# A change to a kernel

A Trainium2 kernel in raw Bass. Each change is traced through the code before it is run; then its result is given, and at the end why.

## The kernel

This version passes the check below. Parts that the changes do not touch are left out, as marked.

~~~python
import numpy as np
import concourse.bass as bass
from concourse import mybir
from contextlib import ExitStack
F32 = mybir.dt.float32
F32R = mybir.dt.float32r
I32 = mybir.dt.int32
U32 = mybir.dt.uint32
ACT = mybir.ActivationFunctionType
ALU = mybir.AluOpType
AX = mybir.AxisListType
P = 128
D = 1024
KT = D // P
BATCH, SEQ = 2, 1024
T = BATCH * SEQ
NT = 512
CHUNKS = T // NT
PAD = 1
def cols(X, c, shift=0):
    per = SEQ // NT
    at = PAD + (c % per) * NT + shift
    return X[:, :, c // per, at:at + NT]
class Stage:
    used = []
    def __init__(self, nc, name):
        self.nc, self.name, self.ctx, self.sems = nc, name, ExitStack(), []
# ... lines 28 to 33 left out
    def sb(self, name, shape, dt=F32):
        return self.ctx.enter_context(self.nc.sbuf_tensor(f"{self.name}_{name}", shape, dt))
    def ps(self, name, shape):
        return self.ctx.enter_context(self.nc.psum_tensor(f"{self.name}_{name}", shape, F32))
    def sem(self, name):
        self.sems.append(self.nc.alloc_semaphore(f"{self.name}_{name}"))
        return self.sems[-1]
# ... lines 41 to 44 left out
class Chain:
    def __init__(self, eng, sem):
        self.eng, self.sem, self.n = eng, sem, 0
    def link(self, ins):
        self.n += 1
        ins.then_inc(self.sem, 1)
        self.eng.wait_ge(self.sem, self.n)
class LayerNorm:
# ... lines 53 to 59 stand in the diff
        self.halved = s.sem("ln_halved")
        self.summed = s.sem("ln_summed")
        self.mean = s.sem("ln_mean")
        self.centred = s.sem("ln_centred")
        self.squared = s.sem("ln_squared")
        self.sqsummed = s.sem("ln_sqsummed")
# ... lines 66 to 71 stand in the diff
        return [slice(q * w, (q + 1) * w) for q in range(n)]
# ... lines 73 to 88 stand in the diff
        g.tensor_tensor(a, z[:, 0:2], z[:, 2:4], ALU.add).then_inc(self.halved, 1)
        g.wait_ge(z_ok, i * KT + 8)
        g.tensor_tensor(b, z[:, 4:6], z[:, 6:8], ALU.add).then_inc(self.halved, 1)
        g.wait_ge(self.halved, 4 * i + 2)
        g.tensor_tensor(a, a, b, ALU.add).then_inc(self.summed, 1)
    def g_sqsums(self, g, i):
        sq = self.sq
        g.wait_ge(self.squared, self.PARTS * i + 1)
        g.tensor_tensor(sq[:, 0:2], sq[:, 0:2], sq[:, 2:4], ALU.add).then_inc(self.halved, 1)
        g.wait_ge(self.squared, self.PARTS * i + 2)
        g.tensor_tensor(sq[:, 4:6], sq[:, 4:6], sq[:, 6:8], ALU.add).then_inc(self.halved, 1)
        g.wait_ge(self.halved, 4 * i + 4)
        g.tensor_tensor(sq[:, 0:2], sq[:, 0:2], sq[:, 4:6], ALU.add).then_inc(self.sqsummed, 1)
    def t_mean(self, t, i):
# ... lines 103 to 105 left out
        t.matmul(self.stats[:, 0, :], self.K.mean_w[:, :], self.part[:, 0], start=True, stop=False)
        t.matmul(self.stats[:, 0, :], self.K.mean_w[:, :], self.part[:, 1], start=False, stop=True).then_inc(self.mean, 1)
    def t_var(self, t, i):
        t.wait_ge(self.sqsummed, i + 1)
        if i:
            t.wait_ge(self.done, i)
        t.matmul(self.stats[:, 1, :], self.K.mean_w[:, :], self.sq[:, 0], start=True, stop=False)
        t.matmul(self.stats[:, 1, :], self.K.mean_w[:, :], self.sq[:, 1], start=False, stop=True).then_inc(self.var, 1)
    def t_mean_tile(self, t, m, z_ok):
        i = CHUNKS - 1
# ... lines 116 to 122 stand in the diff
        i = CHUNKS - 1
        t.wait_ge(self.done, i)
        for q, ks in enumerate(self.parts(i)):
            t.wait_ge(self.squared, self.PARTS * i + q + 1)
            for k in range(ks.start, ks.stop):
                last = t.matmul(self.stats[:, 1, :], self.K.mean_w[:, :], self.sq[:, k], start=k == 0, stop=k == KT - 1)
        last.then_inc(self.var, 1)
    def a_square(self, a, i):
        if i:
# ... lines 132 to 138 stand in the diff
class Consts:
    def __init__(self, nc, ctx):
        sb = lambda n, s: ctx.enter_context(nc.sbuf_tensor(n, s, F32))
        self.X = sb("state", [P, KT, BATCH, PAD + SEQ + PAD])
        self.mean_w = sb("mean_w", [P, P])
        self.eps = sb("eps", [P, 1])
        self.eps6 = sb("eps6", [P, 1])
        self.ident = sb("ident", [P, P])
        self.one = sb("one", [P, 1])
        self.out_stored = ctx.enter_context(nc.semaphore("out_stored"))
        with nc.semaphore("const_set") as set_, nc.Block() as block:
            @block.vector
            def _(v):
                v.memset(self.mean_w[:, :], 1.0 / D)
# ... lines 153 to 155 left out
                for b in range(BATCH):
                    v.memset(self.X[:, :, b, 0:PAD], 0.0)
                    v.memset(self.X[:, :, b, PAD + SEQ:], 0.0)
            @block.gpsimd
            def _(g):
                g.memset(self.ident[:, :], 0.0).then_inc(set_, 1)
                g.wait_ge(set_, 1)
                g.affine_select(out=self.ident[:, :], in_=self.ident[:, :], compare_op=ALU.not_equal,
                                fill=1.0, base=0, pattern=[[-1, P]], channel_multiplier=1)
ACC = 4
class DenseLN:
    NZ = 2
    MEAN_AT, VAR_AT = 0, 3
    CENTRE_AT, SCALE_AT = 0, 4
    TILE_SUMS_AT = {5: (0, 1, 2), 6: (3, 4), 7: (5, 6)}
    def __init__(self, s, K, acc=ACC):
        self.s, self.K, self.ln, self.ACC = s, K, LayerNorm(s, K, self.NZ), acc
        self.acc = s.ps("acc", [P, acc, NT])
        self.acc_ready = s.sem("acc_ready")
        self.acc_free = s.sem("acc_free")
        self.v_order = s.sem("v_order")
    def t_before(self, t, i): pass
    def v_before(self, v, i): pass
    def a_before(self, a, i): pass
    def t_after(self, t, i, m): pass
    def v_after(self, v, i, m): pass
    def a_after(self, a, i): pass
    def t_start(self, t): pass
    def v_start(self, v): pass
    def a_start(self, a): pass
# ... lines 186 to 195 left out
    def tensor(self, t):
        self.t_start(t)
        for i in range(CHUNKS):
            self.t_before(t, i)
            for m in range(KT):
                n = i * KT + m
                if n >= self.ACC:
                    t.wait_ge(self.acc_free, n - self.ACC + 1)
                self.t_tile(t, i, m, self.acc[:, n % self.ACC, :]).then_inc(self.acc_ready, 1)
                self.t_stats(t, n)
                if i == CHUNKS - 1:
                    for k in self.TILE_SUMS_AT.get(m, ()):
                        self.ln.t_mean_tile(t, k, self.acc_free)
                self.t_after(t, i, m)
        for n in range(CHUNKS * KT, (CHUNKS + 1) * KT):
            self.t_stats(t, n)
        self.ln.t_mean_tile(t, KT - 1, self.acc_free)
        self.ln.t_var_last(t)
    def v_stats(self, v, n):
        i = self.due(n, self.CENTRE_AT)
        if i is not None:
            self.ln.v_centre(v, i)
        i = self.due(n, self.SCALE_AT)
        if i is not None:
            self.ln.v_scale(v, i, self.link, cols(self.K.X, i))
    def vector(self, v):
        self.link = Chain(v, self.v_order).link
        self.v_start(v)
        for i in range(CHUNKS):
            self.v_before(v, i)
# ... lines 226 to 234 stand in the diff
        for n in range(CHUNKS * KT, (CHUNKS + 1) * KT):
            self.v_stats(v, n)
        self.ln.v_centre(v, CHUNKS - 1)
        self.ln.v_scale(v, CHUNKS - 1, self.link, cols(self.K.X, CHUNKS - 1))
    def gpsimd(self, g): pass
    def run(self, nc):
        with nc.Block() as block:
# ... lines 242 to 245 left out
            def _(g):
                self.gpsimd(g)
                for i in range(CHUNKS - 1):
                    self.ln.g_sums(g, i, self.acc_free)
                    self.ln.g_sqsums(g, i)
# ... lines 251 to 259 left out
    def scalar(self, a):
        self.a_start(a)
        for i in range(CHUNKS):
            self.a_before(a, i)
            if i:
                self.ln.a_square(a, i - 1)
                self.ln.a_std(a, i - 1)
            self.a_after(a, i)
        self.ln.a_square(a, CHUNKS - 1)
        self.ln.a_std(a, CHUNKS - 1)
class ThinLN(DenseLN):
    NZ = 3
    MEAN_AT, VAR_AT = 3, 8
    CENTRE_AT, SCALE_AT = 3, 9
HEADS, HE = 8, 16
HD = HEADS * HE
# ... lines 276 to 280 left out
class L0Attn:
    def __init__(self, nc, K, w):
        self.nc, self.K, self.w = nc, K, w
    def project(self, s, o):
        nc, K, w = self.nc, self.K, self.w
        W = s.sb("W", [P, KT, 3 * HD])
# ... lines 287 to 289 left out
        acc = s.ps("acc", [P, 4, NT])
        vacc = s.ps("vacc", [P, 2, NT])
        idx_in, b_in = s.sem("idx_in"), s.sem("b_in")
        idx2_ok = s.sem("idx2_ok")
        w_in = [s.sem(f"w_in{k}") for k in range(KT)]
        x_in = [[s.sem(f"x_in{k}_{b_}") for b_ in range(BATCH)] for k in range(KT)]
        acc_ready, hi_ok, lo_ok = s.sem("acc_ready"), s.sem("hi_ok"), s.sem("lo_ok")
        v_ready, v_ok = s.sem("v_ready"), s.sem("v_ok")
        with nc.Block() as block:
            @block.sync
            def _(e):
                e.dma_start(idx[:, :], w["perm"]).then_inc(idx_in, 16)
                e.dma_start(b[:, :], w["qk_b"]).then_inc(b_in, 16)
# ... lines 303 to 314 left out
            def _(v):
                v.wait_ge(idx_in, 16)
                for b_ in range(BATCH):
                    v.tensor_scalar(idx2[:, :, b_], idx[:, :], float(BATCH), float(b_), ALU.mult, ALU.add).then_inc(idx2_ok, 1)
# ... lines 319 to 362 left out
    def attend(self, s, o):
        nc, K, w = self.nc, self.K, self.w
# ... lines 365 to 370 left out
        Kk = s.sb("K", [P, G, SEQ], F32R)
# ... lines 372 to 391 left out
        with nc.Block() as block:
# ... lines 393 to 473 left out
            def _(t):
                t.wait_ge(sel_ok, 2)
                for n, (b, g) in enumerate(steps):
                    for c in range(NST):
                        h = g * G + c // 2
                        at = b * SEQ + (c % 2) * NT
# ... lines 480 to 534 left out
class L0Out(ThinLN):
    def __init__(self, s, K, w, oT):
        super().__init__(s, K)
        self.w, self.oT = w, oT
        self.idx = s.sb("idx", [P, KT], I32)
        self.rows = s.sb("rows", [P, KT, GROUPS * P + 1])
        self.W = s.sb("W", [P, GROUPS, D])
        self.tp = s.ps("tp", [P, 2, NT])
        self.idx_in = s.sem("idx_in")
        self.rows_in = [s.sem(f"rows_in{k}") for k in range(KT)]
        self.turned = s.sem("turned")
        self.w_ok = s.sem("w_ok")
# ... lines 547 to 553 left out
    def t_start(self, t):
        for k in range(KT):
            t.wait_ge(self.rows_in[k], 16)
            for g in range(GROUPS):
                n = k * GROUPS + g
                if n >= 2:
                    t.wait_ge(self.w_ok, n - 1)
                t.transpose(self.tp[:, n % 2, 0:P], self.rows[:, k, g * P:(g + 1) * P], self.K.ident[:, :]).then_inc(self.turned, 1)
        t.wait_ge(self.w_ok, KT * GROUPS)
    def a_start(self, a):
        for k in range(KT):
            for g in range(GROUPS):
                n = k * GROUPS + g
                a.wait_ge(self.turned, n + 1)
                a.activation(self.W[:, g, k * P:(k + 1) * P], self.tp[:, n % 2, 0:P], ACT.Copy).then_inc(self.w_ok, 1)
    def v_start(self, v):
        for k in range(KT):
            v.wait_ge(self.rows_in[k], 16)
# ... lines 572 to 575 left out
    def v_tile(self, v, i, m, acc, z, x):
        return v.scalar_tensor_tensor(z, acc, self.rows[:, m, GROUPS * P:], x, ALU.add, ALU.add)
# ... lines 578 to 583 left out
            o.hi = s1.sb("hi", [P, 2, T], F32R)
            o.lo = s1.sb("lo", [P, 2, T], F32R)
# ... lines 586 to 604 left out
class L0Ffn(DenseLN):
    H, DH, M = 16, 64, 256
    MT = M // P
    def __init__(self, s, K, w):
        super().__init__(s, K, acc=2)
        self.w = w
        self.up = s.sb("up", [P, KT, 2, self.M])
        self.down = s.sb("down", [P, self.H, self.MT, self.DH])
        self.g = s.sb("g", [P, 2, 2, self.MT, NT])
        self.ups = s.ps("ups", [P, 2, self.MT, NT])
        self.zeroed = s.sem("zeroed")
        self.up_in = s.sem("up_in")
        self.down_in = s.sem("down_in")
        self.up_ready = s.sem("up_ready")
        self.g_ok = s.sem("g_ok")
# ... lines 620 to 636 left out
    def t_start(self, t):
        t.wait_ge(self.zeroed, 2)
        t.wait_ge(self.up_in, 32)
        self.t_up(t, 0)
        t.wait_ge(self.down_in, 16)
# ... lines 642 to 651 left out
    def v_tile(self, v, i, m, acc, z, x):
        return v.tensor_tensor(z, acc, x, ALU.add)
    def scalar(self, a):
        for n in range(CHUNKS * KT):
            i, m = divmod(n, KT)
            for j in range(2):
                a.wait_ge(self.up_ready, 2 * n + j + 1)
                if n >= 2:
                    a.wait_ge(self.acc_ready, n - 1)
                a.activation(self.g[:, n % 2, j], self.ups[:, j], ACT.Gelu).then_inc(self.g_ok, 1)
            if i and m == 2:
                self.ln.a_square(a, i - 1)
            if i and m == 4:
                self.ln.a_std(a, i - 1)
        self.ln.a_square(a, CHUNKS - 1)
        self.ln.a_std(a, CHUNKS - 1)
def unpermute(nc, K, w, scratch):
    with Stage(nc, "unperm") as s:
# ... lines 670 to 674 left out
        with nc.Block() as block:
# ... lines 676 to 688 left out
            def _(e):
                e.dma_start(idx[:, :], w["perm"]).then_inc(idx_in, 16)
                rows = scratch.rearrange("(k p b) t -> b p k t", p=P, b=BATCH)
# ... lines 692 to 695 left out
def l0_ffn(nc, K, w):
    with Stage(nc, "l0ffn") as s:
        L0Ffn(s, K, w).run(nc)
    scratch = nc.dram_tensor("l0_state_rows", (D * BATCH, SEQ), F32, kind="Internal").ap()
# ... lines 700 to 707 left out
BLK = 128
UNIT = 256
MASKED = -1.0e9
def conv(nc, K, w, qkv):
# ... lines 712 to 715 left out
    with Stage(nc, "l1conv") as s:
# ... lines 717 to 723 left out
        acc = s.ps("acc", [P, 2, 4, HALF])
        w_in = [s.sem(f"w_in{j}") for j in range(2)]
        mid_in = s.sem("mid_in")
        b_in = s.sem("b_in")
# ... lines 728 to 824 left out
def block_attention(nc, K, w, qkv):
    UNITS = T // UNIT
    HH = 8
    STEPS = UNIT // BLK * (BHEADS // HH)
    place = [(h % 2) * (HH // 2) + h // 2 for h in range(HH)]
    with Stage(nc, "l1att") as s:
# ... lines 831 to 843 left out
        sc = s.ps("sc", [P, HH, BLK])
        tp = s.ps("tp", [P, HH, BLK])
        op = s.ps("op", [P, HH // 2, BLK])
        w_in = s.sem("w_in")
# ... lines 848 to 850 left out
        shifted, exped, p_ok = s.sem("shifted"), s.sem("exped"), s.sem("p_ok")
        turned, pt_ok = s.sem("turned"), s.sem("pt_ok")
# ... lines 853 to 857 left out
        with nc.Block() as block:
# ... lines 859 to 869 left out
            def _(t):
# ... lines 871 to 887 left out
                for u in range(UNITS):
                    at = u * UNIT
# ... lines 890 to 933 left out
            def _(v):
                link = Chain(v, order).link
                v.wait_ge(mask_ok, 2)
                for n in range(UNITS * STEPS):
# ... lines 938 to 941 left out
                    v.scalar_tensor_tensor(x, sc[:, :, :], DH ** -0.5, mask[:, None, :].to_broadcast([P, HH, BLK]), ALU.mult, ALU.add).then_inc(masked, 1)
                    v.wait_ge(masked, n + 1)
                    link(v.tensor_reduce(row[:, 0, :], x, AX.X, ALU.max))
                    v.tensor_tensor(x, x, row[:, 0, :, None].to_broadcast([P, HH, BLK]), ALU.subtract).then_inc(shifted, 1)
# ... lines 946 to 948 left out
                    v.tensor_tensor(x, x, row[:, 2, :, None].to_broadcast([P, HH, BLK]), ALU.mult).then_inc(p_ok, 1)
            @block.scalar
            def _(a):
                a.wait_ge(w_in, 16 * 8)
                n_pj = 0
                def evac(dst, width, bias=None):
# ... lines 955 to 957 left out
                    (a.activation(dst, src, ACT.Copy) if bias is None else
                     a.activation(dst, src, ACT.Identity, bias=bias)).then_inc(pj_ok, 1)
                    n_pj += 1
                def exp(n):
                    a.wait_ge(shifted, n + 1)
                    a.activation(S[:, n % 2], S[:, n % 2], ACT.Exp).then_inc(exped, 1)
                for u in range(UNITS):
# ... lines 965 to 973 left out
                    for st in range(STEPS):
# ... lines 975 to 978 left out
                        a.wait_ge(turned, n + 1)
                        a.activation(PT[:, n % 2], tp[:, :, :], ACT.Copy).then_inc(pt_ok, 1)
# ... lines 981 to 989 left out
class L1Proj(ThinLN):
    def __init__(self, s, K, w, o):
        super().__init__(s, K)
        self.w, self.o = w, o
        self.W = s.sb("W", [P, WK, D])
        self.b = s.sb("b", [P, KT])
        self.w_in, self.b_in = s.sem("w_in"), s.sem("b_in")
    def sync(self, e):
        e.dma_start(self.W[:, :, :], self.w["proj_w"]).then_inc(self.w_in, 16)
        e.dma_start(self.b[:, :], self.w["proj_b"]).then_inc(self.b_in, 16)
    def v_start(self, v):
        v.wait_ge(self.b_in, 16)
    def t_start(self, t):
        t.wait_ge(self.w_in, 16)
    def t_tile(self, t, i, m, acc):
        for k in range(WK):
            last = t.matmul(acc, self.W[:, k, m * P:(m + 1) * P], self.o[:, k, i * NT:(i + 1) * NT], start=k == 0, stop=k == WK - 1)
        return last
    def v_tile(self, v, i, m, acc, z, x):
        return v.scalar_tensor_tensor(z, acc, self.b[:, m:m + 1], x, ALU.add, ALU.add)
# ... lines 1010 to 1018 left out
def host_l1attn(i):
    cw = i['L1_attn_conv_w']
    return dict(conv_w=cw.reshape(3, KT, P, 6, P).transpose(3, 2, 0, 1, 4), conv_b=i['L1_attn_conv_b'].reshape(6, P).T,
        wq=pk(i['L1_attn_wq'].reshape(W3, HW), WK), wk=pk(i['L1_attn_wk'].reshape(W3, HW), WK), wv=pk(i['L1_attn_wv'].reshape(W3, HW), WK),
        bq=i['L1_attn_bq'].reshape(8, P).T, bk=i['L1_attn_bk'].reshape(8, P).T, bv=i['L1_attn_bv'].reshape(8, P).T,
        wo=pk(i['L1_attn_wo'].reshape(HW, W3), 8), bo=i['L1_attn_bo'].reshape(2, P).T,
# ... lines 1025 to 1044 stand in the diff
        self.probs = s.sem("probs")
# ... lines 1046 to 1069 stand in the diff
        link(v.tensor_reduce(self.row[:, 0, :], lg, AX.X, ALU.max))
        v.tensor_tensor(self.p[:, :, :], lg, self.row[:, 0, :, None].to_broadcast([P, QT, E]),
                        ALU.subtract).then_inc(self.shifted, 1)
    def a_exp(self, a, j):
        a.wait_ge(self.shifted, j + 1)
        a.activation(self.p[:, :, :], self.p[:, :, :], ACT.Exp).then_inc(self.exped, 1)
# ... lines 1076 to 1084 stand in the diff
        link(v.tensor_tensor(self.p[:, :, :], self.p[:, :, :], r, ALU.mult))
        for q in range(QT):
            link(v.max(self.best[:, q, :], self.p[:, q, :]))
        for q in range(QT):
            link(v.match_replace(out=self.rest[:, q, :], in_to_replace=self.best[:, q, :], in_values=self.p[:, q, :], imm_value=0.0))
# ... lines 1090 to 1195 stand in the diff
        a.wait_ge(self.outsc, n + 1)
        if n >= 2:
            a.wait_ge(self.acc_free, n - 1)
        a.activation(self.os[:, n % 2, :], self.scaleps[:, 1, :], ACT.Copy).then_inc(self.os_ok, 1)
# ... lines 1200 to 1222 stand in the diff
    with Stage(nc, "l1ffn") as s:
        L1Ffn(s, K, w).run(nc)
def fm(w, cols_=None):
    return np.ascontiguousarray(w.reshape(KT, P, -1).transpose(1, 0, 2))
def host_l1ffn(i):
    return dict(gate=fm(i['L1_ffn_gate_w'].T), bias=i['L1_ffn_bias'].reshape(8,128).T, in_channel=i['L1_ffn_in_channel_scale'],
        out_channel=i['L1_ffn_out_channel_scale'], weight_T=i['L1_ffn_weight'].T)
class L3Ffn(DenseLN):
# ... lines 1231 to 1237 stand in the diff
        self.A = s.sb("A", [P, KT, P])
        self.B = s.sb("B", [P, D])
        self.b = s.sb("b", [P, KT])
# ... lines 1241 to 1246 left out
        self.loraps = s.ps("loraps", [P, 2, NT])
        self.w_in = [s.sem(f"w_in{k}") for k in range(KT)]
        self.small_in = s.sem("small_in")
# ... lines 1250 to 1256 left out
    def sync(self, e):
        e.dma_start(self.r.gate[:, :, :], self.w["router"]).then_inc(self.r.gate_in, 16)
        e.dma_start(self.r.gate_b[:, :], self.w["router_b"].to_broadcast([P, self.N])).then_inc(self.r.gate_in, 16)
        e.dma_start(self.b[:, :], self.w["base_b"]).then_inc(self.small_in, 16)
        e.dma_start(self.map_i[:, :], self.w["expert_map"]).then_inc(self.small_in, 16)
        e.dma_start(self.A[:, :, :], self.w["A"]).then_inc(self.ab_in, 16)
        e.dma_start(self.B[:, :], self.w["B"]).then_inc(self.ab_in, 16)
        for k in range(KT):
            e.dma_start(self.W[:, k, :], self.w["base_T"][k * P:(k + 1) * P, :]).then_inc(self.w_in[k], 16)
    def gpsimd(self, g):
# ... lines 1267 to 1274 stand in the diff
        t.wait_ge(self.spread_ok, 1)
    def v_start(self, v):
        v.wait_ge(self.small_in, 32)
        v.wait_ge(self.r.gate_in, 32)
        v.wait_ge(self.iota_ok, 1)
        self.link(v.tensor_copy(self.map[:, :], self.map_i[:, :]))
        v.wait_ge(self.r.zeroed, 2)
        v.tensor_scalar(self.spread[0:self.N, :], self.expert[:, :], self.map[:, 0:1], None, ALU.is_equal).then_inc(self.spread_ok, 1)
        self.r.v_first(v, self.link)
    def t_before(self, t, i):
        t.wait_ge(self.r.rT_ready, i + 1)
        if i:
            t.wait_ge(self.er_ok, i)
            t.wait_ge(self.hw_ok, i)
        t.matmul(self.loraps[:, 0, :], self.spread[:, :], self.r.rT[:, i % 2, :], start=True, stop=True).then_inc(self.er, 1)
        x = cols(self.K.X, i)
        for k in range(KT):
            last = t.matmul(self.loraps[:, 1, :], self.A[:, k, :], x[:, k, :], start=k == 0, stop=k == KT - 1)
        last.then_inc(self.h, 1)
    def a_before(self, a, i):
        a.wait_ge(self.er, i + 1)
# ... lines 1296 to 1304 stand in the diff
        if i >= 2:
            v.wait_ge(self.acc_ready, (i - 1) * KT)
        v.tensor_tensor(self.hw[:, i % 2, :], self.loraps[:, 1, :], self.w_er[:, :], ALU.mult).then_inc(self.hw_ok, 1)
    def t_tile(self, t, i, m, acc):
        x = cols(self.K.X, i)
        for k in range(KT):
            if i == m == 0:
                t.wait_ge(self.w_in[k], 16)
            t.matmul(acc, self.W[:, k, m * P:(m + 1) * P], x[:, k, :], start=k == 0, stop=False)
        if m == 0:
            t.wait_ge(self.hw_ok, i + 1)
        return t.matmul(acc, self.B[:, m * P:(m + 1) * P], self.hw[:, i % 2, :], start=False, stop=True)
    def v_tile(self, v, i, m, acc, z, x):
# ... lines 1318 to 1333 stand in the diff
def host_l3ffn(i):
    return dict(router=fm(i['L3_ffn_router_W'].T), router_b=i['L3_ffn_router_b'].reshape(1,15), base_b=i['L3_ffn_base_b'].reshape(8,128).T,
        expert_map=i['L3_ffn_expert_map'].reshape(15,1), A=fm(i['L3_ffn_A'].reshape(128,1024).T), B=i['L3_ffn_B'].transpose(0,2,1).reshape(128,1024),
        base_T=i['L3_ffn_base_W'].T)
DIN = 2048
CT = DIN // P
NS = 16
R = 64
TAP = 4
# ... lines 1343 to 1345 left out
def l2_inproj(nc, K, w, xc_dram, ssm_dram):
    with Stage(nc, "l2in") as s:
        W = s.sb("W", [P, 2, KT, P])
# ... lines 1349 to 1356 left out
        sq = s.sb("sq", [P, CHUNKS, NT])
        rs = s.sb("rs", [P, CHUNKS, NT])
        acc = s.ps("acc", [P, 4, NT])
        ssm = s.ps("ssm", [P, CHUNKS, NT])
        w_in = [s.sem(f"w_in{j}") for j in range(2)]
        small_in = s.sem("small_in")
        meanw_ok, pad_ok = s.sem("meanw_ok"), s.sem("pad_ok")
        acc_ready, xp_ok = s.sem("acc_ready"), s.sem("xp_ok")
# ... lines 1365 to 1368 left out
        with nc.Block() as block:
            @block.sync
            def _(e):
                for j in range(2):
                    e.dma_start(W[:, j], w["in_x"][j]).then_inc(w_in[j], 16)
                for dst, name in ((cw, "conv_w"), (cb, "conv_b"), (lnw, "ln_w"), (Wx, "x_proj")):
                    e.dma_start(dst[:], w[name]).then_inc(small_in, 16)
                for ct in range(CT):
                    if ct + 2 < CT:
                        e.wait_ge(acc_ready, CHUNKS * (ct + 1))
                        e.dma_start(W[:, ct % 2], w["in_x"][ct + 2]).then_inc(w_in[ct % 2], 16)
# ... lines 1380 to 1382 left out
                e.dma_start(ssm_dram.rearrange("p (c t) -> p c t", t=NT), sq[:, :, :]).then_inc(ssm_out, 16)
# ... lines 1384 to 1399 left out
            def _(t):
# ... lines 1401 to 1406 left out
                t.wait_ge(small_in, 64)
# ... lines 1408 to 1426 left out
            def _(a):
# ... lines 1428 to 1435 left out
                for ct in range(CT):
                    for i in range(CHUNKS):
# ... lines 1438 to 1442 left out
                        at = TAP - 1 + h * NT
# ... lines 1444 to 1472 left out
NSG = NS // SGR
BLKS = NT // P
def l2_scan(nc, K, w, xc_dram, ssm_dram, y_dram):
    SLOTS = 7
    with Stage(nc, "l2scan") as s:
# ... lines 1478 to 1501 left out
        small_in = s.sem("small_in")
        a_ok = s.sem("a_ok")
        w_in = [s.sem(f"w_in{j}") for j in range(2)]
# ... lines 1505 to 1510 left out
        turned, dtxT_ok = s.sem("turned"), s.sem("dtxT_ok")
# ... lines 1512 to 1524 left out
        with nc.Block() as block:
# ... lines 1526 to 1653 left out
            def _(a):
# ... lines 1655 to 1668 left out
                def gate(q):
# ... lines 1670 to 1695 left out
                for st in range(STEPS):
# ... lines 1697 to 1714 left out
                    if st >= 2:
                        back, at = divmod(st - 2, NSG)
# ... lines 1717 to 1810 left out
class L2Out(DenseLN):
    def __init__(self, s, K, w, y_dram):
        super().__init__(s, K)
        self.w, self.y_dram = w, y_dram
        self.W = s.sb("W", [P, 2, CT, P])
        self.y = s.sb("y", [P, 2, CT, NT])
        self.w_in = [s.sem(f"w_in{j}") for j in range(2)]
        self.y_in = [s.sem(f"y_in{j}") for j in range(2)]
# ... lines 1819 to 1841 left out
    def v_tile(self, v, i, m, acc, z, x):
        return v.tensor_tensor(z, acc, x, ALU.add)
def l2_attn(nc, K, w):
    xc_dram = nc.dram_tensor("l2_xc", (CT, P, T), F32, kind="Internal").ap()
    ssm_dram = nc.dram_tensor("l2_ssm", (P, T), F32, kind="Internal").ap()
    y_dram = nc.dram_tensor("l2_y", (CT, P, T), F32, kind="Internal").ap()
# ... lines 1848 to 1851 left out
def host_l2attn(i):
# ... lines 1853 to 1861 left out
    chan = lambda a: a.reshape(CT, P, -1).transpose(1, 0, 2)
    return dict(in_x=tile(wi[:, :DIN]), in_z=tile(wi[:, DIN:]), conv_w=chan(i['L2_attn_conv_w']), conv_b=chan(i['L2_attn_conv_b'])[..., 0],
        ln_w=lnw, x_proj=chan(xpw), dt_proj=dtp, A_log=chan(i['L2_attn_A_log']), dt_bias=chan(i['L2_attn_dt_bias'])[..., 0],
        D=chan(i['L2_attn_D_param'])[..., 0], out_w=i['L2_attn_out_proj_w'].T.reshape(CT, P, KT, P).transpose(2, 1, 0, 3))
# ... lines 1866 to 1915 left out
class L2Ffn(DenseLN):
    def __init__(self, s, K, w_rows, bias):
        super().__init__(s, K)
        self.W = s.sb("W", [P, KT, D])
        self.b = s.sb("b", [P, KT])
        self.w_rows, self.bias = w_rows, bias
        self.w_in = [s.sem(f"w_in{k}") for k in range(KT)]
        self.b_in = s.sem("b_in")
# ... lines 1924 to 1927 left out
    def v_start(self, v):
        v.wait_ge(self.b_in, 16)
# ... lines 1930 to 1936 left out
    def v_tile(self, v, i, m, acc, z, x):
        return v.scalar_tensor_tensor(z, acc, self.b[:, m:m + 1], x, ALU.add, ALU.add)
def l2_ffn(nc, K, w):
    scratch = nc.dram_tensor("l2_rows", (D, D), F32, kind="Internal").ap()
# ... lines 1941 to 1946 left out
DA = D // 4
DK = DA // P
QTS = SEQ // P
def l3_project(nc, K, w, qk, vt):
    with Stage(nc, "l3proj") as s:
        W = s.sb("W", [P, KT, 3 * DA])
        b = s.sb("b", [P, 2 * DK])
        acc = s.ps("acc", [P, 4, NT])
        vacc = s.ps("vacc", [P, 2, NT])
        w_in = [s.sem(f"w_in{k}") for k in range(KT)]
        b_in = s.sem("b_in")
        acc_ready, acc_ok, v_ready, v_ok = (s.sem(x) for x in ("acc_ready", "acc_ok", "v_ready", "v_ok"))
# ... lines 1959 to 1998 left out
def l3_attend(nc, K, w, qk, vt, oT):
    with Stage(nc, "l3att") as s:
        bv = s.sb("bv", [P, DK])
        E = s.sb("E", [P, 2, SEQ])
# ... lines 2003 to 2008 left out
        sc, nm, exped, e_ok, turned, pt_ok, op_ready, o_ok = (
            s.sem(x) for x in ("sc", "nm", "exped", "e_ok", "turned", "pt_ok", "op_ready", "o_ok"))
# ... lines 2011 to 2085 left out
class L3Out(ThinLN):
    def __init__(self, s, K, w, o):
        super().__init__(s, K)
        self.w, self.o = w, o
        self.W = s.sb("W", [P, DK, D])
        self.b = s.sb("b", [P, KT])
        self.w_in, self.b_in = s.sem("w_in"), s.sem("b_in")
# ... lines 2093 to 2095 left out
    def v_start(self, v):
        v.wait_ge(self.b_in, 16)
    def t_start(self, t):
        t.wait_ge(self.w_in, 16)
# ... lines 2100 to 2103 left out
    def v_tile(self, v, i, m, acc, z, x):
        return v.scalar_tensor_tensor(z, acc, self.b[:, m:m + 1], x, ALU.add, ALU.add)
# ... lines 2106 to 2120 left out
def store_state(nc, K, out):
    with nc.Block() as block:
        @block.sync
        def _(e):
            rows = out.rearrange("(k p) (b t) -> b p k t", p=P, b=BATCH)
# ... lines 2126 to 2131 left out
        K = Consts(nc, ctx)
# ... lines 2133 to 2170 left out
~~~

## The check

Each version is built for the chip and then run in the instruction-level simulator with its race detector on. The run must end, and the outputs must be finite and agree with the reference within bounds. A version can fail by a data race, a semaphore race, a deadlock, NaN or inf, wrong values, a read of memory that it has not written, or a refusal by the build. The simulator fills memory that was never written with NaN and refuses most reads of bytes that still belong to an earlier tile.

## Change 1, to the kernel above

~~~diff
--- before.py
+++ after.py
@@ -53,7 +53,7 @@
     PARTS, LAST_PARTS = 2, 4
     def __init__(self, s, K, nz=2):
         self.s, self.K, self.nz = s, K, nz
-        self.z = s.sb("z", [P, nz, KT, NT])
+        self.z = s.sb("z", [P, nz, KT, NT]) if nz else None
         self.sq = s.sb("sq", [P, KT, NT])
         self.part = s.sb("part", [P, 4, NT])
         self.stats = s.ps("stats", [P, 2, NT])
@@ -66,6 +66,8 @@
         self.var = s.sem("ln_var")
         self.stdok = s.sem("ln_std")
         self.done = s.sem("ln_done")
+    def chunk(self, i):
+        return self.z[:, i % self.nz] if self.nz else cols(self.K.X, i)
     def parts(self, i):
         n = self.LAST_PARTS if i == CHUNKS - 1 else self.PARTS
         w = KT // n
@@ -73,16 +75,16 @@
     def v_centre(self, v, i):
         v.wait_ge(self.mean, i + 1)
         for ks in self.parts(i):
-            z = self.z[:, i % self.nz, ks]
+            z = self.chunk(i)[:, ks]
             m = self.stats[:, 0:1, :].to_broadcast([P, ks.stop - ks.start, NT])
             v.tensor_tensor(z, z, m, ALU.subtract).then_inc(self.centred, 1)
     def v_scale(self, v, i, link, out):
         v.wait_ge(self.stdok, i + 1)
         link(v.reciprocal(self.stats[:, 1, :], self.stats[:, 1, :]))
         r = self.stats[:, 1:2, :].to_broadcast([P, KT, NT])
-        v.tensor_tensor(out, self.z[:, i % self.nz], r, ALU.mult).then_inc(self.done, 1)
+        v.tensor_tensor(out, self.chunk(i), r, ALU.mult).then_inc(self.done, 1)
     def g_sums(self, g, i, z_ok):
-        z, a, b = self.z[:, i % self.nz], self.part[:, 0:2], self.part[:, 2:4]
+        z, a, b = self.chunk(i), self.part[:, 0:2], self.part[:, 2:4]
         g.wait_ge(z_ok, i * KT + 4)
         if i:
             g.wait_ge(self.mean, i)
@@ -116,7 +118,7 @@
         if m == 0:
             t.wait_ge(self.centred, self.PARTS * i)
         t.wait_ge(z_ok, i * KT + m + 1)
-        last = t.matmul(self.stats[:, 0, :], self.K.mean_w[:, :], self.z[:, i % self.nz, m], start=m == 0, stop=m == KT - 1)
+        last = t.matmul(self.stats[:, 0, :], self.K.mean_w[:, :], self.chunk(i)[:, m], start=m == 0, stop=m == KT - 1)
         if m == KT - 1:
             last.then_inc(self.mean, 1)
     def t_var_last(self, t):
@@ -132,7 +134,7 @@
             a.wait_ge(self.var, i)
         for q, ks in enumerate(self.parts(i)):
             a.wait_ge(self.centred, self.PARTS * i + q + 1)
-            a.activation(self.sq[:, ks], self.z[:, i % self.nz, ks], ACT.Square).then_inc(self.squared, 1)
+            a.activation(self.sq[:, ks], self.chunk(i)[:, ks], ACT.Square).then_inc(self.squared, 1)
     def a_std(self, a, i):
         a.wait_ge(self.var, i + 1)
         a.activation(self.stats[:, 1, :], self.stats[:, 1, :], ACT.Sqrt, bias=self.K.eps[:, :]).then_inc(self.stdok, 1)
@@ -226,9 +228,9 @@
             for m in range(KT):
                 n = i * KT + m
                 v.wait_ge(self.acc_ready, n + 1)
-                if m == 0 and i >= self.NZ:
+                if self.NZ and m == 0 and i >= self.NZ:
                     v.wait_ge(self.ln.done, i - self.NZ + 1)
-                self.v_tile(v, i, m, self.acc[:, n % self.ACC, :], self.ln.z[:, i % self.NZ, m, :],
+                self.v_tile(v, i, m, self.acc[:, n % self.ACC, :], self.ln.chunk(i)[:, m, :],
                             cols(self.K.X, i)[:, m, :]).then_inc(self.acc_free, 1)
                 self.v_stats(v, n)
                 self.v_after(v, i, m)
@@ -1025,20 +1027,22 @@
         proj_w=pk(i['L1_attn_proj_w'], 2), proj_b=i['L1_attn_proj_b'].reshape(8, P).T)
 QT = NT // P
 class Router:
-    def __init__(self, s, K, E, rT_used, top=None):
-        self.s, self.K, self.E, self.top = s, K, E, top
+    def __init__(self, s, K, E, rT_used, top=None, stack=False, lgT=None):
+        self.s, self.K, self.E, self.top, self.stack = s, K, E, top, stack
         self.gate = s.sb("gate", [P, KT, E])
         self.gate_b = s.sb("gate_b", [P, E]) if top else None
+        self.lgT = s.sb("lgT", [E, NT])[:, :] if lgT is None else lgT
         self.p = s.sb("p", [P, QT, E])
-        self.kept = s.sb("kept", [P, QT, E])
-        self.rest = s.sb("rest", [P, QT, E])
-        self.best = s.sb("best", [P, QT, 8])
+        self.kept = s.sb("kept", [P, QT, P if stack else E])
+        self.rest = s.sb("rest", [P, QT, E]) if top else None
+        self.best = s.sb("best", [P, QT, 8]) if top else None
         self.row = s.sb("row", [P, 2, QT])
-        self.rT = s.sb("rT", [P, 2, NT])
+        self.rT = s.sb("rT", [P, 2, NT], F32R if stack else F32)
         self.ps = s.ps("router", [P, NT])
-        self.psT = s.ps("routerT", [E, NT])
         self.gate_in = s.sem("gate_in")
         self.zeroed = s.sem("zeroed")
+        self.scored = s.sem("scored")
+        self.lgT_ok = s.sem("lgT_ok")
         self.logits = s.sem("logits")
         self.shifted = s.sem("shifted")
         self.exped = s.sem("exped")
@@ -1046,24 +1050,32 @@
         self.turned = s.sem("turned")
         self.rT_ready = s.sem("rT_ready")
         self.rT_used = rT_used
-    def t_logits(self, t, j):
+    def t_score(self, t, j):
         if j == 0:
             t.wait_ge(self.gate_in, 16 * (2 if self.top else 1))
         else:
-            t.wait_ge(self.shifted, j)
+            t.wait_ge(self.rT_ready, j)
         x = cols(self.K.X, j)
+        for k in range(KT):
+            last = t.matmul(self.ps[0:self.E, :], self.gate[:, k, :], x[:, k, :], start=k == 0, stop=k == KT - 1)
+        last.then_inc(self.scored, 1)
+    def a_lgT(self, a, j):
+        a.wait_ge(self.scored, j + 1)
+        if j:
+            a.wait_ge(self.logits, j)
+        a.activation(self.lgT, self.ps[0:self.E, :], ACT.Copy).then_inc(self.lgT_ok, 1)
+    def t_logits(self, t, j):
+        t.wait_ge(self.lgT_ok, j + 1)
         for q in range(QT):
-            for k in range(KT):
-                last = t.matmul(self.ps[:, q * self.E:(q + 1) * self.E], x[:, k, q * P:(q + 1) * P], self.gate[:, k, :],
-                                start=k == 0, stop=k == KT - 1)
+            last = t.transpose(self.ps[:, q * self.E:(q + 1) * self.E], self.lgT[:, q * P:(q + 1) * P], self.K.ident[0:self.E, 0:self.E])
         last.then_inc(self.logits, 1)
     def v_shift(self, v, j, link):
         E = self.E
         v.wait_ge(self.logits, j + 1)
-        if j:
-            v.wait_ge(self.turned, j)
         lg = self.ps[:, 0:QT * E].rearrange("p (q e) -> p q e", e=E)
         if self.top:
+            if j:
+                v.wait_ge(self.turned, j)
             v_b = self.gate_b[:, None, :].to_broadcast([P, QT, E])
             link(v.tensor_tensor(self.rest[:, :, :], lg, v_b, ALU.add))
             lg = self.rest[:, :, :]
@@ -1076,9 +1088,17 @@
     def v_probs(self, v, j, link):
         E = self.E
         v.wait_ge(self.exped, j + 1)
+        if j:
+            v.wait_ge(self.turned, j)
         link(v.tensor_reduce(self.row[:, 0, :], self.p[:, :, :], AX.X, ALU.add))
         link(v.reciprocal(self.row[:, 1, :], self.row[:, 0, :]))
         r = self.row[:, 1, :, None].to_broadcast([P, QT, E])
+        if self.stack:
+            four = self.kept[:, :, :].rearrange("p q (j e) -> p q j e", j=4)
+            for q4 in range(4):
+                last = v.tensor_tensor(four[:, :, q4, 0:E], self.p[:, :, :], r, ALU.mult)
+            last.then_inc(self.probs, 1)
+            return
         if not self.top:
             v.tensor_tensor(self.kept[:, :, :], self.p[:, :, :], r, ALU.mult).then_inc(self.probs, 1)
             return
@@ -1090,106 +1110,142 @@
         v.tensor_tensor(self.kept[:, :, :], self.p[:, :, :], self.rest[:, :, :], ALU.subtract).then_inc(self.probs, 1)
     def t_turn(self, t, j):
         t.wait_ge(self.probs, j + 1)
-        if j:
-            t.wait_ge(self.rT_ready, j)
+        rows = P if self.stack else self.E
         for q in range(QT):
-            last = t.transpose(self.psT[0:self.E, q * P:(q + 1) * P], self.kept[:, q, :], self.K.ident[:, :])
+            last = t.transpose(self.ps[0:rows, q * P:(q + 1) * P], self.kept[:, q, :], self.K.ident[:, :])
         last.then_inc(self.turned, 1)
-    def v_rT(self, v, j):
+    def v_rT(self, v, j, link):
         v.wait_ge(self.turned, j + 1)
         if j >= 2:
             v.wait_ge(self.rT_used, (j - 1) * KT)
-        v.tensor_copy(self.rT[0:self.E, j % 2, :], self.psT[0:self.E, :]).then_inc(self.rT_ready, 1)
-    def t_after(self, t, i, m):
-        if i + 1 < CHUNKS and m == 1:
-            self.t_logits(t, i + 1)
-        if i + 1 < CHUNKS and m == 4:
-            self.t_turn(t, i + 1)
-    def v_after(self, v, i, m, link):
-        if i + 1 < CHUNKS and m == 1:
-            self.v_shift(v, i + 1, link)
-        if i + 1 < CHUNKS and m == 2:
-            self.v_probs(v, i + 1, link)
-        if i + 1 < CHUNKS and m == 4:
-            self.v_rT(v, i + 1)
+        if not self.stack:
+            v.tensor_copy(self.rT[0:self.E, j % 2, :], self.ps[0:self.E, :]).then_inc(self.rT_ready, 1)
+            return
+        link(v.tensor_copy(self.rT[:, j % 2, :], self.ps[:, :]))
+        for at in (32, 96):
+            part = self.rT[at:at + 32, j % 2, :]
+            last = v.tensor_tensor(part, self.ps[at:at + 32, :], part.bitcast(F32), ALU.subtract)
+        last.then_inc(self.rT_ready, 1)
     def g_zero(self, g, operand):
-        g.memset(self.rT[:, :, :], 0.0).then_inc(self.zeroed, 1)
+        g.memset(self.kept[:, :, :] if self.stack else self.rT[:, :, :], 0.0).then_inc(self.zeroed, 1)
         g.memset(operand, 0.0).then_inc(self.zeroed, 1)
     def v_first(self, v, link):
         v.wait_ge(self.zeroed, 2)
         self.v_shift(v, 0, link)
         self.v_probs(v, 0, link)
-        self.v_rT(v, 0)
+        self.v_rT(v, 0, link)
     def t_first(self, t):
+        self.t_score(t, 0)
         self.t_logits(t, 0)
         self.t_turn(t, 0)
 class L1Ffn(DenseLN):
     E = 8
+    NZ = 0
+    SCALE_AT = 4
     def __init__(self, s, K, w):
-        super().__init__(s, K, acc=2)
+        super().__init__(s, K, acc=3)
         self.w = w
-        self.r = Router(s, K, self.E, self.acc_ready)
-        self.W = s.sb("W", [P, KT, D])
+        self.xf = s.sb("xf", [P, 2, NT])
+        self.r = Router(s, K, self.E, self.acc_ready, stack=True, lgT=self.xf[0:self.E, 0, :])
+        self.W = s.sb("W", [P, KT, D], F32R)
         self.b = s.sb("b", [P, KT])
-        self.chan = s.sb("chan", [P, 2, D])
-        self.xs = s.sb("xs", [P, KT, NT])
+        self.chan = s.sb("chan", [P, 2, D], F32R)
+        self.stage = self.ln.sq[:, :, :].rearrange("p (a h) t -> p a (h t)", a=4)
+        self.raw = self.stage[:, 0:2]
+        self.hi = s.sb("hi", [P, 2, KT, NT], F32R)
+        self.lo = s.sb("lo", [P, 2, KT, NT], F32R)
         self.os = s.sb("os", [P, 2, NT])
         self.scaleps = s.ps("scaleps", [P, 2, NT])
         self.w_in = [s.sem(f"w_in{k}") for k in range(KT)]
-        self.small_in = s.sem("small_in")
+        self.b_in = s.sem("b_in")
+        self.raw_in = s.sem("raw_in")
+        self.chan_hi, self.chan_lo = s.sem("chan_hi"), s.sem("chan_lo")
         self.signed = s.sem("signed")
         self.insc = s.sem("insc")
-        self.xs_ok = s.sem("xs_ok")
+        self.xf_ok, self.hi_ok, self.lo_ok = s.sem("xf_ok"), s.sem("hi_ok"), s.sem("lo_ok")
         self.outsc = s.sem("outsc")
         self.os_ok = s.sem("os_ok")
     def sync(self, e):
         e.dma_start(self.r.gate[:, :, :], self.w["gate"]).then_inc(self.r.gate_in, 16)
-        e.dma_start(self.b[:, :], self.w["bias"]).then_inc(self.small_in, 16)
+        e.dma_start(self.b[:, :], self.w["bias"]).then_inc(self.b_in, 16)
         e.wait_ge(self.r.zeroed, 2)
-        e.dma_start(self.chan[0:self.E, 0, :], self.w["in_channel"]).then_inc(self.small_in, 16)
-        e.dma_start(self.chan[0:self.E, 1, :], self.w["out_channel"]).then_inc(self.small_in, 16)
+        for at in range(0, P, 32):
+            for a, name in enumerate(("in_channel", "out_channel")):
+                e.dma_start(self.raw[at:at + self.E, a, :], self.w[name]).then_inc(self.raw_in, 16)
         for k in range(KT):
-            e.dma_start(self.W[:, k, :], self.w["weight_T"][k * P:(k + 1) * P, :]).then_inc(self.w_in[k], 16)
+            if k == 2:
+                e.wait_ge(self.chan_lo, 1)
+            if k >= 4:
+                e.wait_ge(self.signed, k - 3)
+            e.dma_start(self.stage[:, (k + 2) % 4], self.w["weight_T"][k * P:(k + 1) * P, :]).then_inc(self.w_in[k], 16)
     def gpsimd(self, g):
-        self.r.g_zero(g, self.chan[:, :, :])
+        self.r.g_zero(g, self.raw)
+    def t_scale(self, t, i, k):
+        n = i * KT + k
+        if k == 0:
+            t.wait_ge(self.r.rT_ready, i + 1)
+        if n == 0:
+            t.wait_ge(self.chan_lo, 1)
+        else:
+            t.wait_ge(self.xf_ok, n)
+        t.matmul(self.scaleps[:, 0, :], self.chan[:, 0, k * P:(k + 1) * P], self.r.rT[:, i % 2, :],
+                 start=True, stop=True).then_inc(self.insc, 1)
+    def v_product(self, v, i, k):
+        v.wait_ge(self.insc, i * KT + k + 1)
+        if i or k >= 2:
+            v.wait_ge(self.lo_ok, i * KT + k - 1)
+        v.tensor_tensor(self.xf[:, k % 2, :], cols(self.K.X, i)[:, k, :], self.scaleps[:, 0, :], ALU.mult).then_inc(self.xf_ok, 1)
+    def a_hi(self, a, i, k):
+        a.wait_ge(self.xf_ok, i * KT + k + 1)
+        if k == 0 and i >= 2:
+            a.wait_ge(self.acc_ready, (i - 1) * KT)
+        a.activation(self.hi[:, i % 2, k, :], self.xf[:, k % 2, :], ACT.Copy).then_inc(self.hi_ok, 1)
+    def v_lo(self, v, i, k):
+        v.wait_ge(self.hi_ok, i * KT + k + 1)
+        v.tensor_tensor(self.lo[:, i % 2, k, :], self.xf[:, k % 2, :], self.hi[:, i % 2, k, :].bitcast(F32), ALU.subtract).then_inc(self.lo_ok, 1)
+    def t_start(self, t):
+        self.r.t_first(t)
+        for k in range(KT):
+            self.t_scale(t, 0, k)
+    def v_start(self, v):
+        v.wait_ge(self.chan_hi, 1)
+        v.wait_ge(self.raw_in, 16 * 8)
+        v.tensor_tensor(self.chan[64:P], self.raw[64:P], self.chan[64:P].bitcast(F32), ALU.subtract).then_inc(self.chan_lo, 1)
+        self.r.v_first(v, self.link)
+        for k in range(KT):
+            self.v_product(v, 0, k)
+            if k:
+                self.v_lo(v, 0, k - 1)
+        self.v_lo(v, 0, KT - 1)
+        v.wait_ge(self.b_in, 16)
     def a_start(self, a):
+        a.wait_ge(self.raw_in, 16 * 8)
+        a.activation(self.chan[:, :, :], self.raw, ACT.Copy).then_inc(self.chan_hi, 1)
+        self.r.a_lgT(a, 0)
         self.r.a_exp(a, 0)
         for k in range(KT):
             a.wait_ge(self.w_in[k], 16)
-            a.activation(self.W[:, k, :], self.W[:, k, :], ACT.Sign).then_inc(self.signed, 1)
-    def t_start(self, t):
-        self.r.t_first(t)
-        t.wait_ge(self.small_in, 48)
-    def v_start(self, v):
-        v.wait_ge(self.small_in, 48)
-        self.r.v_first(v, self.link)
-    def t_before(self, t, i):
-        t.wait_ge(self.r.rT_ready, i + 1)
-        for m in range(KT):
-            if i or m:
-                t.wait_ge(self.xs_ok, i * KT + m)
-            t.matmul(self.scaleps[:, 0, :], self.chan[:, 0, m * P:(m + 1) * P], self.r.rT[:, i % 2, :],
-                     start=True, stop=True).then_inc(self.insc, 1)
-    def v_before(self, v, i):
-        x = cols(self.K.X, i)
-        if i:
-            v.wait_ge(self.acc_ready, i * KT)
-        for m in range(KT):
-            v.wait_ge(self.insc, i * KT + m + 1)
-            v.tensor_tensor(self.xs[:, m, :], x[:, m, :], self.scaleps[:, 0, :], ALU.mult).then_inc(self.xs_ok, 1)
+            a.activation(self.W[:, k, :], self.stage[:, (k + 2) % 4], ACT.Sign).then_inc(self.signed, 1)
+            self.a_hi(a, 0, k)
     def t_tile(self, t, i, m, acc):
         n = i * KT + m
+        ahead = 2 * (m - 4) if m >= 4 and i + 1 < CHUNKS else None
+        if ahead is not None:
+            self.t_scale(t, i + 1, ahead)
         if n:
             t.wait_ge(self.os_ok, n)
-        sc = t.matmul(self.scaleps[:, 1, :], self.chan[:, 1, m * P:(m + 1) * P], self.r.rT[:, i % 2, :],
-                      start=True, stop=True)
-        sc.then_inc(self.outsc, 1)
+        t.matmul(self.scaleps[:, 1, :], self.chan[:, 1, m * P:(m + 1) * P], self.r.rT[:, i % 2, :],
+                 start=True, stop=True).then_inc(self.outsc, 1)
         for k in range(KT):
             if n == 0:
                 t.wait_ge(self.signed, k + 1)
             if m == 0:
-                t.wait_ge(self.xs_ok, i * KT + k + 1)
-            last = t.matmul(acc, self.W[:, k, m * P:(m + 1) * P], self.xs[:, k, :], start=k == 0, stop=k == KT - 1)
+                t.wait_ge(self.lo_ok, i * KT + k + 1)
+            if k == KT // 2 and ahead is not None:
+                self.t_scale(t, i + 1, ahead + 1)
+            W = self.W[:, k, m * P:(m + 1) * P]
+            t.matmul(acc, W, self.hi[:, i % 2, k, :], start=k == 0, stop=False)
+            last = t.matmul(acc, W, self.lo[:, i % 2, k, :], start=False, stop=k == KT - 1)
         return last
     def a_os(self, a, i, m):
         n = i * KT + m
@@ -1200,23 +1256,49 @@
     def v_tile(self, v, i, m, acc, z, x):
         n = i * KT + m
         v.wait_ge(self.os_ok, n + 1)
-        self.link(v.tensor_tensor(z, acc, self.os[:, n % 2, :], ALU.mult))
-        return v.scalar_tensor_tensor(z, z, self.b[:, m:m + 1], x, ALU.add, ALU.add)
+        os = self.os[:, n % 2, :]
+        self.link(v.tensor_tensor(os, acc, os, ALU.mult))
+        return v.scalar_tensor_tensor(x, os, self.b[:, m:m + 1], x, ALU.add, ALU.add)
     def t_after(self, t, i, m):
-        self.r.t_after(t, i, m)
+        if i + 1 < CHUNKS:
+            if m == 0:
+                self.r.t_score(t, i + 1)
+            if m == 1:
+                self.r.t_logits(t, i + 1)
+            if m == 2:
+                self.r.t_turn(t, i + 1)
     def v_after(self, v, i, m):
-        self.r.v_after(v, i, m, self.link)
+        if i + 1 < CHUNKS:
+            if m == 1:
+                self.r.v_shift(v, i + 1, self.link)
+                self.r.v_probs(v, i + 1, self.link)
+            if m == 2:
+                self.r.v_rT(v, i + 1, self.link)
+            if 3 <= m < 7:
+                for k in (2 * (m - 3), 2 * (m - 3) + 1):
+                    self.v_product(v, i + 1, k)
+                    if k:
+                        self.v_lo(v, i + 1, k - 1)
+            if m == 7:
+                self.v_lo(v, i + 1, KT - 1)
     def scalar(self, a):
         self.a_start(a)
         for i in range(CHUNKS):
+            more = i + 1 < CHUNKS
             for m in range(KT):
                 self.a_os(a, i, m)
+                if more and m == 1:
+                    a.wait_ge(self.lo_ok, (i + 1) * KT)
+                    self.r.a_lgT(a, i + 1)
                 if i and m == 1:
                     self.ln.a_square(a, i - 1)
-                if i + 1 < CHUNKS and m == 3:
+                if more and m == 2:
                     self.r.a_exp(a, i + 1)
-                if i and m == 4:
+                if i and m == 3:
                     self.ln.a_std(a, i - 1)
+                if more and m >= 4:
+                    for k in (2 * (m - 4), 2 * (m - 4) + 1):
+                        self.a_hi(a, i + 1, k)
         self.ln.a_square(a, CHUNKS - 1)
         self.ln.a_std(a, CHUNKS - 1)
 def l1_ffn(nc, K, w):
@@ -1231,7 +1313,7 @@
     N, E, R = 15, 8, 16
     SCALING = 2.0
     def __init__(self, s, K, w):
-        super().__init__(s, K, acc=2)
+        super().__init__(s, K, acc=3)
         self.w = w
         self.r = Router(s, K, self.N, self.acc_ready, top=8)
         self.W = s.sb("W", [P, KT, D])
@@ -1267,8 +1349,6 @@
         self.r.g_zero(g, self.spread[:, :])
         g.iota(self.expert[:, :], pattern=[[1, self.E], [0, self.R]], base=0, channel_multiplier=0,
                allow_small_or_imprecise_dtypes=True).then_inc(self.iota_ok, 1)
-    def a_start(self, a):
-        self.r.a_exp(a, 0)
     def t_start(self, t):
         self.r.t_first(t)
         t.wait_ge(self.ab_in, 32)
@@ -1296,9 +1376,21 @@
         if i:
             a.wait_ge(self.hw_ok, i)
         a.activation(self.w_er[:, :], self.loraps[:, 0, :], ACT.Copy, scale=self.SCALING).then_inc(self.er_ok, 1)
-    def a_after(self, a, i):
-        if i + 1 < CHUNKS:
-            self.r.a_exp(a, i + 1)
+    def scalar(self, a):
+        self.r.a_lgT(a, 0)
+        self.r.a_exp(a, 0)
+        for i in range(CHUNKS):
+            self.a_before(a, i)
+            if i:
+                self.ln.a_square(a, i - 1)
+            if i + 1 < CHUNKS:
+                self.r.a_lgT(a, i + 1)
+            if i:
+                self.ln.a_std(a, i - 1)
+            if i + 1 < CHUNKS:
+                self.r.a_exp(a, i + 1)
+        self.ln.a_square(a, CHUNKS - 1)
+        self.ln.a_std(a, CHUNKS - 1)
     def v_before(self, v, i):
         v.wait_ge(self.h, i + 1)
         v.wait_ge(self.er_ok, i + 1)
@@ -1318,16 +1410,18 @@
         return v.scalar_tensor_tensor(z, acc, self.b[:, m:m + 1], x, ALU.add, ALU.add)
     def t_after(self, t, i, m):
         if i + 1 < CHUNKS and m == 1:
+            self.r.t_score(t, i + 1)
+        if i + 1 < CHUNKS and m == 2:
             self.r.t_logits(t, i + 1)
         if i + 1 < CHUNKS and m == 7:
             self.r.t_turn(t, i + 1)
     def v_after(self, v, i, m):
-        if i + 1 < CHUNKS and m == 1:
+        if i + 1 < CHUNKS and m == 2:
             self.r.v_shift(v, i + 1, self.link)
         if i + 1 < CHUNKS and m == 6:
             self.r.v_probs(v, i + 1, self.link)
         if i + 1 < CHUNKS and m == 7:
-            self.r.v_rT(v, i + 1)
+            self.r.v_rT(v, i + 1, self.link)
 def l3_ffn(nc, K, w):
     with Stage(nc, "l3ffn") as s:
         L3Ffn(s, K, w).run(nc)
~~~

### Trace

1. The hunks in order.
- LayerNorm: `z` is None when `nz` is 0; `chunk(i)` then returns `cols(K.X, i)`; centre, scale, sums, mean tile and square use it.
- DenseLN.vector: the `done` wait is skipped for `NZ == 0`.
- Router: new `lgT`, sems `scored` and `lgT_ok`, `kept` [P,QT,P] when stacked, `rT` F32R; `psT` removed, transposes go to `ps`; new `t_score`, `a_lgT`, stacked `v_probs` and `v_rT`.
- L1Ffn: acc=3, `xf`, `hi`, `lo`, `stage` as a view of `ln.sq`, `raw`, `chan` and `W` F32R, new pipeline.
- L3Ffn: acc=3, own `scalar`, shifted router positions.

2. PSUM. L1Ffn: acc 3, stats 2, router 1, scaleps 2, total 8 banks. L3Ffn: acc 3, stats 2, router 1, loraps 2, total 8. Both fit exactly.

3. SBUF for L1Ffn, KiB per partition. State: 8*2*1026*4 = 65,664 B. LN: sq 16, part 8. xf 4, gate 0.25, p 0.125, kept 4*128*4 = 2, row small, rT 4, W 32, b small, chan 8, hi 32, lo 32, os 4. The sum is 16+8+4+0.25+0.125+2+4+32+8+32+32+4 = 142.4, plus X 64.1, mean_w 0.5, ident 0.5: 207.5 KiB. That is within 5 KiB of about 208, so bytes: X 65,664; mean_w 512; eps, eps6, one 12; ident 512: 66,700. LN 16,384+8,192 = 24,576. xf 4,096. gate 8*8*4 = 256. p 4*8*4 = 128. kept 2,048. row 32. rT 4,096. W 32,768. b 32. chan 8,192. hi 32,768. lo 32,768. os 4,096. Stage: 24,576+121,280 = 145,856. Total 212,556 B; the limit is about 212,800 B. About 250 B remain. Small tensors padded to 32 B would add about 84 B (three 4-byte constants); still it fits. `best` and `rest` are None with `top=None`, and `lgT` is passed, so nothing else is allocated there. The small margin looks planned.

4. `stage` is sq [P,8,512] viewed as [P,4,1024]; `raw` is slots 0 and 1. Weight k lands in slot (k+2)%4: k=0→2, 1→3, 2→0, 3→1, 4→2. For k=2, `wait_ge(chan_lo, 1)`: the final reader of raw is `v_start`, and the ACT copy precedes it by `chan_hi`. k=4 waits signed ≥ 1, meaning slot 2's Sign of k=0 is done; k=7 waits signed ≥ 4. Closed. Slot rows 64-127 of raw are read by `v_start` after 8 DMAs (4 offsets × 2 names): 16*8. The zeroing memset precedes by `zeroed` 2. First write of sq by `a_square(0)` in chunk 1 follows the Signs on the same engine; these completed since `signed` gates tile 0.

5. `chan` hi/lo arithmetic: rows 0-7, 32-39 hold hi, 64-71, 96-103 become lo. rT: `link(tensor_copy(rT, ps))` gives hi everywhere; at 32 and 96 it becomes lo. Products: hi·hi, hi·lo, lo·hi, lo·lo. `four` has stride 32 groups, each with E=8 columns, the rest zeroed by `g_zero`. Correct split. Does v_probs need `zeroed`? `v_first` waits `zeroed` 2. The three earlier copies in `v_probs` carry no inc; only the last one does, and the race detector wants each write ordered for the PE. VectorE is a strict FIFO queue and completes in order, so the last increment covers them. `v_rT`'s two subtractions use the same form, as do the final reads. The unlinked `row[:,1]` read follows a `link`.

6. Partition starts: `part` at 32 and 96, span 32; the `chan[64:P]` operand starts at 64 with 64 partitions. Inputs all share the start quadrant. `ps[at:..]` is PSUM with an SBUF second input. One PSUM input each. In-place output F32R with a bitcast F32 input: same addresses, elementwise.

7. Router bank, one bank shared by score, logits and turn. `t_score(j)` waits `rT_ready` ≥ j: DVE's last read of ps done. `a_lgT` waits scored j+1, and writes `lgT`, which is xf slot 0 in L1. `t_logits` waits `lgT_ok`. Does it cover the score write over ACT's read? Yes. `v_shift` reads ps after logits; `t_turn` waits `probs`, which follows `shifted` by `exped`. `v_rT` waits turned. ACT's `p` in-place is gated by shifted. `v_shift` for j writes `p` without a turned wait; when not top, the previous reader of `p` is `v_probs` on the same engine. Prior to a_exp, its completion: `probs` and later links order it. For L3 (top), `rest` and `p` are likewise covered by `turned`.

8. xf slot 0 as lgT at chunk i+1: ACT waits `lo_ok ≥ (i+1)*KT` then writes it; all earlier products and lo reads are done. PE reads lgT in `t_logits`; the next writer of xf slot 0 is `v_product(i+1,0)`, after `insc`, after `t_scale`, after `rT_ready`, after turned: ordered. In the first chunk, `lo_ok` is nothing and `v_product(0,0)` comes after insc. `a_lgT` waits `logits ≥ j`. Closed.

9. Counts of xf: `v_product(i,k)` waits `lo_ok ≥ i*8+k-1`. For n=2, lo_ok 1: lo 0 done frees slot 0. `v_start` order: product 0, product 1, lo 0, product 2 (needs lo_ok 1) good. At i=1,k=0: needs 7; by then 8. k=1: lo_ok ≥ 8, satisfied. ACT read of slot is covered via hi_ok. `t_scale` n waits xf_ok n: scaleps bank 0 read done.

10. Deadlock run, i=0. PE `t_start`: scales 0..7 need products, which need hi from ACT; ACT's loop waits w_in[k] then Sign then a_hi; w_in[4] waits signed 1. No PE dependency. Then tile (0,0): scaleps 1 → outsc; ACT `a_os(0)` gives os_ok; n=1 waits os_ok 1. m=0: `t_score(1)` waits rT_ready 1. Tile 1, then `t_logits(1)` waits lgT_ok 2: ACT order a_os(0,0), a_os(0,1), then lo_ok 8, lgT. a_os(0,1) needs outsc 2, issued at tile 1. Good. DVE after v_tile m=1: v_shift waits logits 2, then `v_probs` waits exped 2. ACT does a_exp at m=2 after a_os(0,2), which waits outsc 3, issued by PE tile 2 at its start, which waits `os_ok` 2 only and acc_free for n≥3. `a_os` n=2 waits acc_free ≥ 1, done. PE's tile 2 runs, then t_turn waits probs 2. Good. DVE v_tile m=2 waits os_ok 3, then v_rT. m=3: v_after products 0,1 wait insc 9, 10. PE tile 4 issues scale 8 at its start (rT_ready 2) and scale 9 midway; tile 3 precedes and needs acc_free ≥ 1. Tile 4 needs acc_free ≥ 2. DVE product 1 then lo 0 waits hi_ok 9: ACT a_hi(1,0) occurs at m=4 after a_os(0,4), which needs outsc 5 and acc_free ≥ 3. acc_free 4 is already given at m=3. Good. PE scale 9 waits xf_ok 9, from product 0. Product 1 is ahead of lo 0: fine. The next DVE m=4: v_tile 4, needing acc_ready 5. m=4 products 2,3: insc 11 from tile 5 start, os_ok 5; a_os(0,5) in ACT follows a_hi(1,0), a_hi(1,1), which need xf_ok 9, 10: available. Product 2 waits lo_ok 9. Good. The end m=7 issues lo 15, awaiting hi_ok 16, at ACT m=7. Closed.

11. Stats for i ≥ 1. due with SCALE_AT=4, CENTRE_AT 0, MEAN_AT 0, VAR_AT 3. DVE at i=1,m=0 centres chunk 0 after PE's mean matmul at (1,0), needing GpSimd's part sums. ACT a_square(0) at m=1 is preceded by `lo_ok 16`, available, then lgT(2), needing scored 2+1 = 3 from PE m=0, which waits rT_ready 2. PE t_stats precede t_after: mean at n=8. Then square; GpSimd; PE var at n=11 (m=3), std at ACT m=3: `a_os(1,3)` precedes; outsc 12 issued before. DVE scale at m=4. ACT m=3 a_std waits var 1, PE t_stats after tile 11, needing acc_free ≥ 9. Good. ACT at m=4 next.

12. In-place chunk in X: does PE or anyone still read cols(X,i) raw after v_tile overwrites it? Score(i) ran in chunk i-1; products(i) ran on DVE in chunk i-1. PE score reads precede rT_ready. Closed. g_sums reads cols(X,i) after acc_free; v_centre waits mean. v_tile's own x in-place on DVE only. The halved temporaries are unaffected. `os` written in place by DVE: a_os n waits acc_free ≥ n-1. Fine. The X view: cols on [P,KT,BATCH,1026] gives [P,KT,512], sliced `[:, ks]` works.

13. hi/lo slots: chunk i ≥ 2's a_hi waits acc_ready (i-1)*KT; v_lo follows hi_ok of the same k, so lo is covered. rT slot: `rT_used` (j-1)*KT, scale readers earlier. For j=2, chunk 0 done; PE FIFO covers insc.

14. L3Ffn: ACT order a_before(i), square(i-1), lgT(i+1), std(i-1), exp(i+1). Chunk 0: lgT(1) needs scored after tile m=1; lgT_ok for m=2. DVE shift at m=2, exp, probs m=6. Chunk 1: a_square(0) needs centre at n=8. DVE: v_before(1), tile, centre at m=0. std needs var at n=11; exp(2) needs shift at m=2 earlier than scale at m=4. ACT waits var before exp; probs at m=6. PE reaches m=3 with acc_free ≥ 9. Closed. lgT for L3 is its own [15,512], ident[0:15,0:15]; `gate_b` waits 32. Score of 15 columns. `rT[0:15]` F32. L3 space: shrunk by no `z` change; added 2 KiB lgT only; its other tensors are modest.

15. FP32R operands: matmuls pair chan/rT, W/hi, W/lo, all F32R, each written as F32R by an engine. Transpose of `kept` F32 with F32 ident into F32. Sign output of weights is exact in F32R. GpSimd memset on kept is F32.

16. Forecast: the riskiest new access is lgT sharing xf slot 0, closed by `a.wait_ge(self.lo_ok, (i + 1) * KT)` and the rT_ready chain; the tightest fact is 436 spare bytes. No fault is found, so a pass is expected.

Verdict before the run: it passes the check (chance of passing: 77 in 100).

### Result

The version passed the check. It also gave the right result on a Trainium2 chip.

## Why change 1 passed

A near version deadlocked:

~~~text
DeadlockException: Deadlock detected!
simulate(): machine quiescent with 30 timeline(s) still parked — deadlock:
  core 0 I-10155: parked on SemWait { wait: SyncWait { sync_type: semaphore, id: 97, ant_name: Some("barrier_Pool_Activation_PE_DVE_SP_release"), wait_mode: sem_ge_imm, wait_value: Some(1), wait_reg: None }, receive_overhead_ns: 0 }
  core 0 I-8601: parked on SemWait { wait: SyncWait { sync_type: semaphore, id: 112, ant_name: Some("l1ffn_acc_free"), wait_mode: sem_ge_imm, wait_value: Some(8), wait_reg: None }, receive_overhead_ns: 35 }
[cut]
~~~

From that version to this one:

~~~diff
--- before.py
+++ after.py
@@ -1266,5 +1266,5 @@
             if m == 1:
                 self.r.t_logits(t, i + 1)
-            if m == 3:
+            if m == 2:
                 self.r.t_turn(t, i + 1)
     def v_after(self, v, i, m):
@@ -1272,13 +1272,14 @@
             if m == 1:
                 self.r.v_shift(v, i + 1, self.link)
+                self.r.v_probs(v, i + 1, self.link)
             if m == 2:
-                self.r.v_probs(v, i + 1, self.link)
-            if m == 3:
                 self.r.v_rT(v, i + 1, self.link)
-            if m >= 4:
-                for k in (2 * (m - 4), 2 * (m - 4) + 1):
+            if 3 <= m < 7:
+                for k in (2 * (m - 3), 2 * (m - 3) + 1):
                     self.v_product(v, i + 1, k)
-                for k in (2 * (m - 4), 2 * (m - 4) + 1):
-                    self.v_lo(v, i + 1, k)
+                    if k:
+                        self.v_lo(v, i + 1, k - 1)
+            if m == 7:
+                self.v_lo(v, i + 1, KT - 1)
     def scalar(self, a):
         self.a_start(a)
~~~

The place most easily broken is tile 4 of chunk 0. `t_tile` issues `t_scale(t, i + 1, ahead)` at its start and `t_scale(t, i + 1, ahead + 1)` at `k == KT // 2`. The second call has n = 9 and waits `xf_ok` 9, which only product (1,0) on VectorE posts.

In the passing version `if 3 <= m < 7:` puts that product after tile 3's `v_tile`. VectorE issues it before `v.wait_ge(self.acc_ready, n + 1)` for n = 4, so tile 4 can finish.

The near version had `if m >= 4:`. VectorE waited for `acc_ready` 5 before product (1,0), while the tensor queue, inside tile 4, waited `xf_ok` 9 before it could post `acc_ready` 5. `acc_free` stays at 4. The message's wait for `l1ffn_acc_free` 8 is likely GpSimd's `g.wait_ge(z_ok, i * KT + 8)` with i = 0, a bystander whose wait for 4 had passed. The printed part of the message shows neither wait of the pair; the cycle is read from the code.

The rule comes from the code: a queue parked on a wait issues nothing after it, so a product needed inside a tile must precede the wait for that tile's end. The lag of `v_lo` by one product still meets `lo_ok` 9 for product (1,2).

The trace in hindsight. Step 10 decided it: "PE scale 9 waits xf_ok 9, from product 0", with that product placed at m = 3, ahead of `v_tile` 4. That is exactly the dependency the near version broke, though step 16 named the `lgT` slot as riskiest.

Step 10's "No PE dependency" is false: the Sign of weight 0 stands behind `a_lgT(a, 0)` and `a_exp(a, 0)`, which wait for PE's `scored` and, through `shifted`, its `logits`, and each later Sign stands behind an `a_hi` that needs PE's `insc`. No cycle follows, since each of these waits is for an earlier step. The byte sum in step 3 (212,556) and the counts in steps 9 to 14 recompute.

Step 11 rests on the left-out `due` and `t_stats`. Step 5's "completes in order" goes beyond the Trainium skill, which gives VectorE a strict FIFO queue; step 3's "looks planned" is a guess. The build settles that the space fits. The simulator pass settles the checker's view of the unlinked writes, and the chip run shows a right result there, not an ordering guarantee.

To carry over. When a change prefetches the next chunk inside a tile's matmul group, check that every result awaited mid-tile is issued on its producer's queue before that queue waits for the same tile's completion.
